# A change to a kernel

A Trainium2 kernel in raw Bass. Each change is traced through the code before it is run; then its result is given, and at the end why.

## The inputs

From the reference program:

~~~python
kernel_name = 'mk_adaln_d2_jaxref_r8_a2eda2'
~~~

The reference program's inputs, by name, type and shape:

~~~text
L0_attn_tokens: float32 [32, 256, 128]
L0_attn_norm_w: float32 [128]
L0_attn_Wq: float32 [128, 1024]
L0_attn_Wkv: float32 [128, 1024]
L0_attn_Wout: float32 [512, 128]
L0_attn_q_gamma: float32 [16, 64]
L0_attn_k_gamma: float32 [8, 64]
L0_ffn_gate_w: float32 [16, 128]
L0_ffn_bias_e: float32 [16]
L0_ffn_up_w: float32 [16, 64, 128]
L0_ffn_down_w: float32 [16, 128, 64]
L0_ffn_shared_up: float32 [256, 128]
L0_ffn_shared_down: float32 [128, 256]
L0_c: float32 [32, 128]
L0_wmod: float32 [128, 768]
L1_attn_W_DQ: float32 [128, 32]
L1_attn_W_UQ: float32 [32, 128]
L1_attn_W_QR: float32 [32, 64]
L1_attn_W_DKV: float32 [128, 32]
L1_attn_W_UK: float32 [32, 128]
L1_attn_W_UV: float32 [32, 128]
L1_attn_W_KR: float32 [128, 4]
L1_attn_W_O: float32 [128, 128]
L1_ffn_w1_w: float32 [512, 128]
L1_ffn_w1_s: float32 [512]
L1_ffn_w2_w: float32 [512, 128]
L1_ffn_w2_s: float32 [512]
L1_ffn_h1_w: float32 [512, 512]
L1_ffn_h1_s: float32 [512]
L1_ffn_h2_w: float32 [512, 512]
L1_ffn_h2_s: float32 [512]
L1_ffn_w3_w: float32 [128, 512]
L1_ffn_w3_s: float32 [128]
L1_c: float32 [32, 128]
L1_wmod: float32 [128, 768]
~~~

## The kernel

This version passes the check below. Parts that the changes do not touch are left out, as marked.

~~~python
from contextlib import ExitStack
import numpy as np
import concourse.bass as bass
from concourse import mybir
F32 = mybir.dt.float32
F16 = mybir.dt.float16
I32 = mybir.dt.int32
ALU = mybir.AluOpType
ACT = mybir.ActivationFunctionType
AX = mybir.AxisListType
P = 128
B, N, D = 32, 256, 128
TT = N // P
TILES = B * TT
LN_EPS = 1e-5
QH, KH, DH = 16, 8, 64
G2 = QH // KH
HPG = 4
GROUPS = QH // HPG
QW, KW = QH * DH, KH * DH
# ... lines 21 to 24 left out
NG, EG = 4, 4
# ... lines 26 to 30 left out
BANK = 512
# ... lines 32 to 41 left out
        def sb(name, shape, dt=F32):
            return ctx.enter_context(nc.sbuf_tensor(name, shape, dt))
# ... lines 44 to 46 left out
        self.rs = sb("rs", [P, TILES])
# ... lines 48 to 53 left out
        self.id32 = sb("id32", [P, P])
        self.id16 = sb("id16", [P, P], F16)
RSQRT_MAGIC = float(0x5F3759DF)
def ln_scales(dve, c, s_ln, at, tiles):
    rs, var, tmp, half = (x[:, tiles] for x in (c.rs, c.var, c.tmp, c.half))
# ... lines 59 to 91 left out
        last = dve.tensor_copy(c.mv[:, n * tiles:(n + 1) * tiles, :], c.agg[:, 0:tiles, :])
    last.then_inc(s_st, 1)
def setup(nc, c, ins, loads):
    with ExitStack() as ctx:
        def sb(name, shape, dt=F32):
            return ctx.enter_context(nc.sbuf_tensor(name, shape, dt))
# ... lines 98 to 113 left out
        def _(sp):
# ... lines 115 to 122 left out
        def _(gp):
# ... lines 124 to 130 left out
        def _(act):
# ... lines 132 to 135 left out
        def _(pe):
# ... lines 137 to 149 left out
        def _(dve):
            for l in range(2):
                dve.wait_ge(s_exp, l + 1)
                dve.tensor_scalar(sg[l][:, :], sg[l][:, :], 1.0, None, ALU.add).then_inc(s_sg, 1)
# ... lines 154 to 163 left out
            dve.tensor_scalar(out[:, :, :, 1, :], got[:, :, :, 1, :], 1.0, None, ALU.add)
# ... lines 165 to 172 left out
            dve.scalar_tensor_tensor(out[:, :, :, 2, :], sgn[:, :, :, :], -1.0, mag[:, :, :, :],
                                     ALU.add, ALU.mult).then_inc(s_gate, 1)
            dve.wait_ge(s_gate, 4)
ATTENTION0_LOADS = 6
def attention0_weights(nc, ctx):
    return Weights(nc, ctx, "a", wq=(D, QW), wkv=(D, 2 * KW), wo=(P, KW // P, D), nw=(D, 1), gam=(P, QW + KW),
                   gk=(P, KW))
def attention0_load(sp, w, ins):
    sp.dma_start(w["wq"][:, :], ins["L0_attn_Wq"]).then_inc(w.s_loaded, 16)
    sp.dma_start(w["wkv"][:, :], ins["L0_attn_Wkv"]).then_inc(w.s_loaded, 16)
    sp.dma_start(w["wo"][:, :, :], ins["L0_attn_Wout"].rearrange("(j p) n -> p j n", p=P)).then_inc(w.s_loaded, 16)
    sp.dma_start(w["nw"][:, :], ins["L0_attn_norm_w"].rearrange("(p a) -> p a", a=1)).then_inc(w.s_loaded, 16)
    sp.dma_start(w["gam"][:, 0:QW],
# ... lines 186 to 188 left out
def attention0(nc, c, weights):
    with ExitStack() as ctx:
        def sb(name, shape, dt=F32):
            return ctx.enter_context(nc.sbuf_tensor(name, shape, dt))
        def sem(name):
            return ctx.enter_context(nc.semaphore('a_' + name))
        wq, wkv, wo, nw, gam, gk = (weights[key] for key in ('wq', 'wkv', 'wo', 'nw', 'gam', 'gk'))
        QK = QW + KW
        VW = DH + 2
        heads = QH + KH
        MS = TT * heads
# ... lines 200 to 216 stand in the diff
        pr = [sb(f'pr{k}', [P, SC]) for k in range(2)]
        rl = [sb(f'rl{k}', [P, TT, G2]) for k in range(2)]
        on = [sb(f'on{k}', [P, TT, G2, DH]) for k in range(2)]
        as_ = sb('as', [P, TT, KW])
        at = sb('at', [P, KW // P, N])
        og = sb('og', [D, N])
        pS = ctx.enter_context(nc.psum_tensor('a_pS', [P, 3 * BANK], F32))
# ... lines 224 to 231 stand in the diff
        s_qk, s_sq, s_qg, s_ss, s_f, s_qn, s_hi, s_lo = (
            sem(x) for x in ('qk', 'sq', 'qg', 'ss', 'f', 'qn', 'hi', 'lo'))
        s_qt, s_qs, s_kt, s_ks = (sem(x) for x in ('qt', 'qs', 'kt', 'ks'))
        s_k2, s_v, s_va = (sem(x) for x in ('k2', 'v', 'va'))
        s_sc, s_th, s_pr, s_mk, s_pv, s_rl, s_on, s_as = (
            sem(x) for x in ('sc', 'th', 'pr', 'mk', 'pv', 'rl', 'on', 'as'))
        s_aT, s_at, s_o, s_og, s_oT, s_st = (sem(x) for x in ('aT', 'at', 'o', 'og', 'oT', 'st'))
        block = ctx.enter_context(nc.Block())
        @block.sync
        def _(sp):
            for n in range(B):
# ... lines 243 to 255 stand in the diff
        def pe_mean_square(pe, n):
            pe.wait_ge(s_hsq, n + 1)
            for t in range(TT):
# ... lines 259 to 298 stand in the diff
            w = wkv[:, 0:KW] if b == 2 else wq[:, b * BANK:(b + 1) * BANK]
# ... lines 300 to 344 stand in the diff
            if p == 0:
                pe.wait_ge(s_va, 2 * n + 2)
# ... lines 347 to 349 left out
            w, v = pr[g % 2], va[n % 2]
            for gg in range(G2):
                hh = p % 2 * G2 + gg
                for t in range(TT):
                    out = pO[p % 2][:, (t * G2 + gg) * VW:(t * G2 + gg + 1) * VW]
                    pe.matmul(out, w[:, hh * N + t * P:hh * N + (t + 1) * P], v[:, 0, p, :], start=True, stop=t == 0)
                last = pe.matmul(out, w[:, HPG * N + hh * P:HPG * N + (hh + 1) * P], v[:, 1, p, :], start=False, stop=True)
            last.then_inc(s_pv, 1)
# ... lines 358 to 390 stand in the diff
        def pe_out_back(pe, n):
            pe.wait_ge(s_og, n + 1)
            for t in range(TT):
                last = pe.transpose(pW[2][:, t * P:(t + 1) * P], og[:, t * P:(t + 1) * P], c.id32[:, :])
            last.then_inc(s_oT, 1)
        @block.tensor
        def _(pe):
            pe.wait_ge(s_prep, 5)
            for n in range(-3, B + 1):
                if 0 <= n < B:
# ... lines 401 to 459 stand in the diff
            if step == 0:
                dve.wait_ge(c.s_x[(n + 2) // SAMPLES_OF_LOAD], 16)
# ... lines 462 to 465 left out
            elif step == 1:
# ... lines 467 to 471 left out
            elif step == 2:
# ... lines 473 to 475 left out
                last = dve.tensor_scalar(ss[n % 2][:, LN:], ag[:, 0:TT, 1], LN_EPS, None, ALU.add)
# ... lines 477 to 480 left out
        def dve_normalise(dve, n):
            if n >= 2:
                dve.wait_ge(s_f, 9 * (n - 2) + 8)
                dve.wait_ge(s_ln, 4 * (n - 2) + 4)
            if n >= 1:
# ... lines 486 to 492 stand in the diff
            dve.wait_ge(s_ms, n + 1)
            if n >= 2:
                dve.wait_ge(s_f, 9 * n - 9)
            dve.tensor_scalar(ss[n % 2][:, MS:LN], pW[1][:, 0:TT], RMS_EPS, None, ALU.add).then_inc(s_msv, 1)
        def dve_gain(dve, n, m):
            t, b = m // 3, OF_BLOCK[m]
            if m == 0 and n == 0:
                dve.wait_ge(s_gam, 5)
            if n >= 2 and m == 0:
                dve.wait_ge(s_lo, 4 * n - 4)
            dve.wait_ge(s_sq, 6 * n + m + 1)
            cols = slice(b * BANK, (b + 1) * BANK)
            dve.tensor_tensor(qg[n % 2][:, t, cols], pW[BANK_OF[m]][:, :], gam[:, cols], ALU.mult).then_inc(s_qg, 1)
        def dve_sums(dve, n, t):
# ... lines 507 to 525 stand in the diff
                dve.wait_ge(s_f, base + 2)
                dve.tensor_tensor(a, a, s, ALU.mult).then_inc(s_f, 1)
                dve.wait_ge(s_f, base + 3)
                dve.scalar_tensor_tensor(b, a, -10.0 / 3.0, a, ALU.add, ALU.mult).then_inc(s_f, 1)
            else:
                dve.wait_ge(s_f, base + 4)
                dve.scalar_tensor_tensor(r, b, 5.0, r, ALU.add, ALU.mult).then_inc(s_f, 1)
# ... lines 533 to 535 left out
                dve.scalar_tensor_tensor(b, a, -0.375 * 0.0703125, r, ALU.mult, ALU.mult).then_inc(s_f, 1)
# ... lines 537 to 549 stand in the diff
            dve.wait_ge(s_pv, 8 * n + p + 1)
            o = pO[p % 2][:, 0:TT * G2 * VW].rearrange('p (t g w) -> p t g w', t=TT, w=VW)
            dve.reciprocal(rl[p % 2][:, :, :], o[:, :, :, DH]).then_inc(s_rl, 1)
            dve.wait_ge(s_rl, 8 * n + p + 1)
# ... lines 554 to 566 stand in the diff
        def dve_measure(dve, n, step):
            measure(dve, c, s_st, n, TT, step)
        @block.vector
        def _(dve):
            first = slice(0, 2 * TT)
# ... lines 572 to 580 left out
            dve.tensor_copy(c.mv[:, first, :], ag[:, :, :]).then_inc(s_in, 1)
# ... lines 582 to 647 stand in the diff
            dve.wait_ge(s_st, 4 * B)
            ln_scales(dve, c, s_in, 3 + LN_STEPS, slice(0, TILES))
        def act_modulate(act, n):
            act.wait_ge(s_xT, n + 1)
            if n >= 2:
                act.wait_ge(s_v, 2 * n - 2)
            act.activation(hT[n % 2][:, :], pW[1][:, 0:N], ACT.Identity, scale=c.mod[:, 0, 1, n:n + 1], bias=c.mod[:, 0, 0, n:n + 1]).then_inc(s_hT, 1)
            act.wait_ge(s_hT, n + 1)
            if n >= 1:
                act.wait_ge(s_ms, n)
            act.activation(hsq[:, :], hT[n % 2][:, :], ACT.Square).then_inc(s_hsq, 1)
# ... lines 659 to 681 stand in the diff
                act.wait_ge(s_oT, n)
            act.activation(og[:, :], pW[2][:, 0:N], ACT.Copy, scale=c.mod[:, 0, 2, n:n + 1]).then_inc(s_og, 1)
        def act_softmax(act, n, g):
            act.wait_ge(s_sc, 4 * n + g + 1)
            if n or g:
                act.wait_ge(s_pr, 4 * n + g)
            act.activation(th[:, :], pS[:, :], ACT.Tanh, scale=1.0 / SOFTCLAMP).then_inc(s_th, 1)
            act.wait_ge(s_th, 4 * n + g + 1)
            if n or g >= 2:
                act.wait_ge(s_pv, 8 * n + 2 * g - 2)
            act.activation(pr[g % 2][:, :], th[:, :], ACT.Exp, scale=SOFTCLAMP * DH ** (-0.5)).then_inc(s_pr, 1)
        def act_take_heads(act, n, t):
# ... lines 694 to 754 stand in the diff
            for part in (p[:, 0:HPG * N].rearrange('p (h i) -> p h i', i=N)[:, :, 0:P], p[:, HPG * N:].rearrange('p (h i) -> p h i', i=P)):
                last = gp.affine_select(out=part, in_=part, compare_op=ALU.is_ge, fill=0.0, base=0, pattern=[[0, HPG], [1, P]], channel_multiplier=-1)
            last.then_inc(s_mk, 1)
        def gp_sum(gp, n, p):
# ... lines 759 to 762 left out
            gp.tensor_tensor(as_[:, :, p * DH:(p + 1) * DH], o[:, :, 0, :], o[:, :, 1, :], ALU.add).then_inc(s_as, 1)
        @block.gpsimd
        def _(gp):
            gp.memset(ones[:, :], 1.0 / D).then_inc(s_prep, 1)
            for v in va:
                gp.memset(v[:, :, :, DH:VW], 1.0).then_inc(s_prep, 1)
            gp.wait_ge(weights.s_loaded, 16 * ATTENTION0_LOADS)
            gp.tensor_scalar(gam[:, 0:QW], gam[:, 0:QW], 1.0, float(DH) ** 0.5, ALU.add, ALU.mult).then_inc(s_gam, 1)
            gp.tensor_scalar(gk[:, :], gk[:, :], 1.0, None, ALU.add).then_inc(s_gam, 1)
            gp.memset(gam[:, QW:], float(DH) ** 0.5).then_inc(s_gam, 1)
            gp.wait_ge(s_gam, 3)
# ... lines 774 to 780 stand in the diff
                    gp_sum(gp, n - 1, 6)
                    gp_sum(gp, n - 1, 7)
# ... lines 783 to 805 stand in the diff
    return Weights(nc, ctx, "b", un=(P, RT + ST, D), dn=(D, (RT + ST) * P), gn=(E, D), bias=(P, E))
# ... lines 807 to 816 left out
def moe(nc, c, weights, ahead):
    with ExitStack() as ctx:
        def sb(name, shape, dt=F32):
            return ctx.enter_context(nc.sbuf_tensor('b_' + name, shape, dt))
# ... lines 821 to 826 left out
        IT = RT + ST
# ... lines 828 to 832 left out
        sel = sb('sel', [P, RT, P], F16)
        lt4 = sb('lt4', [P, NG, NG])
        xn = sb('xn', [P, T4, D])
        hT = [sb(f'hT{k}', [D, W]) for k in range(2)]
# ... lines 837 to 844 left out
        cwp = sb('cwp', [P, T4, P], F16)
        cwT = [sb(f'cwT{k}', [P, W], F16) for k in range(2)]
        r, q, a = ([sb(f'{x}{k}', [P, W]) for k in range(4)] for x in ('r', 'q', 'a'))
        og = sb('og', [D, W])
        pX, pR, pD, pB = (ctx.enter_context(nc.psum_tensor('b_p' + x, [P, BANK], F32)) for x in 'XRDB')
        pU = [ctx.enter_context(nc.psum_tensor(f'b_pU{k}', [P, BANK], F32)) for k in range(2)]
        pC = [ctx.enter_context(nc.psum_tensor(f'b_pC{k}', [P, BANK], F32)) for k in range(2)]
        s_k, s_km, s_turned, s_taken, s_ln = (sem(x) for x in ('k', 'km', 'turned', 'taken', 'ln'))
        s_xn, s_xT, s_hT, s_lg, s_ex, s_rt, s_cT, s_cw = (
            sem(x) for x in ('xn', 'xT', 'hT', 'lg', 'ex', 'rt', 'cT', 'cw'))
        s_up, s_r, s_sq, s_cb, s_a, s_dn = (sem(x) for x in ('up', 'r', 'sq', 'cb', 'a', 'dn'))
        s_og, s_oT, s_st = (sem(x) for x in ('og', 'oT', 'st'))
# ... lines 857 to 864 left out
        def _(sp):
# ... lines 866 to 919 left out
        def _(pe):
            pe.wait_ge(weights.s_loaded, 16 * MOE_LOADS)
            for m, (_, blocks) in enumerate(turns):
                if m >= len(turn_banks):
                    pe.wait_ge(s_taken, m - len(turn_banks) + 1)
                at = 0
# ... lines 926 to 969 left out
        def dve_normalise(dve, n):
            if n >= 1:
                dve.wait_ge(s_xT, n)
            for t in range(T4):
                last = normalise(dve, c, xn[:, t, :], n * T4 + t)
            last.then_inc(s_xn, 1)
# ... lines 976 to 997 left out
        def dve_group_ranks(dve, n):
# ... lines 999 to 1011 left out
            every = [x[:, :, :].rearrange('p t (g e) -> p (t g) e', e=EG) for x in (mk, sc)]
# ... lines 1013 to 1049 left out
        def dve_add(dve, n):
            dve.wait_ge(s_oT, n + 1)
            add_to_x(dve, c, s_st, n, T4, pB[:, :])
# ... lines 1053 to 1055 left out
        def _(dve):
# ... lines 1057 to 1099 left out
        def act_modulate(act, n):
            if n >= 2:
                act.wait_ge(s_up, IT * (n - 1))
            act.wait_ge(s_xT, n + 1)
            for m in range(S2):
                last = act.activation(hT[n % 2][:, m * N:(m + 1) * N], pX[:, m * N:(m + 1) * N], ACT.Identity, scale=c.mod[:, 0, 4, n * S2 + m:n * S2 + m + 1], bias=c.mod[:, 0, 3, n * S2 + m:n * S2 + m + 1])
            last.then_inc(s_hT, 1)
# ... lines 1107 to 1114 left out
        def act_square(act, n, u):
            act.wait_ge(s_r, IT * n + u + 1)
            j = u - ST
            if u < ST:
                to = a[(IT * n + u) % 4]
                if n >= 1:
                    act.wait_ge(s_dn, IT * n + u - 3)
            else:
                to = q[j % 4]
# ... lines 1124 to 1139 left out
        def _(act):
# ... lines 1141 to 1168 left out
        def _(gp):
# ... lines 1170 to 1193 left out
def attention1_weights(nc, ctx):
    HD = H1 * DC
    return Weights(nc, ctx, "c", dq=(D, LAT), dkv=(D, LAT), up=(LAT, 3 * HD + H1 * DR), kr=(D, DR), wo=(HD, D),
                   tab=(P, 2 * N))
def attention1_load(sp, w, ins):
    HD = H1 * DC
# ... lines 1200 to 1208 left out
def attention1(nc, c, weights, ahead):
    with ExitStack() as ctx:
        def sb(name, shape, dt=F32):
            return ctx.enter_context(nc.sbuf_tensor('c_' + name, shape, dt))
        def sem(name):
            return ctx.enter_context(nc.semaphore('c_' + name))
        HD = H1 * DC
        VW = 32
# ... lines 1217 to 1222 left out
        xn, hT = sb('xn', [P, TT, D]), sb('hT', [D, N])
        qk = sb('qk', [P, groups, 2 * N])
        va = [sb(f'va{k}', [P, TT, H1, VW]) for k in range(3)]
# ... lines 1226 to 1228 left out
        an, at, og = sb('an', [P, TT, H1, DC]), sb('at', [HD, N]), sb('og', [D, N])
        pS = ctx.enter_context(nc.psum_tensor('c_pS', [P, HPG, BANK], F32))
        pA, pB, pC, pD = (ctx.enter_context(nc.psum_tensor('c_p' + x, [P, BANK], F32)) for x in 'ABCD')
        s_turned, s_taken, s_wm, s_ws, s_wr, s_z, s_ln = (
            sem(x) for x in ('turned', 'taken', 'wm', 'ws', 'wr', 'z', 'ln'))
        s_xn, s_xT, s_hT, s_qk, s_ev, s_v, s_va = (sem(x) for x in ('xn', 'xT', 'hT', 'qk', 'ev', 'v', 'va'))
        s_sc, s_ex, s_cl, s_mk, s_pv, s_vu = (sem(x) for x in ('sc', 'ex', 'cl', 'mk', 'pv', 'vu'))
        s_aT, s_rl, s_nm, s_bT, s_at, s_o, s_og, s_oT, s_st = (
# ... lines 1237 to 1257 left out
        def pe_values(pe, n):
            if n >= 1:
                pe.wait_ge(s_ev, 4 * n)
            for t in range(TT):
                last = pe.matmul(pB[:, t * HD:(t + 1) * HD], hT[:, t * P:(t + 1) * P], wv[:, :], start=True, stop=True)
            last.then_inc(s_v, 1)
# ... lines 1264 to 1274 left out
        def pe_weighted_values(pe, n, half):
# ... lines 1276 to 1288 left out
        def pe_heads_back(pe, n, t):
            if t == 0:
                pe.wait_ge(s_vu, 2 * n + 2)
                if n >= 1:
                    pe.wait_ge(s_st, 4 * n - 3)
            else:
                pe.wait_ge(s_nm, 2 * n + 1)
            for g in range(groups):
                last = pe.transpose(pD[:, g * P:(g + 1) * P], vu[n % 2][:, g, t * P:(t + 1) * P], c.id32[:, :])
            last.then_inc(s_aT, 1)
# ... lines 1299 to 1312 left out
        def _(pe):
# ... lines 1314 to 1371 left out
        def dve_normalise(dve, n, t):
            dve.wait_ge(s_aT, 2 * n + t + 1)
            heads = pD[:, :].rearrange('p (h w) -> p h w', w=VW)
            if n >= 1:
                dve.wait_ge(s_nm, 2 * n)
            dve.reciprocal(rl[:, t, :], heads[:, :, DC]).then_inc(s_rl, 1)
            dve.wait_ge(s_rl, 2 * n + t + 1)
            if n >= 1:
                dve.wait_ge(s_bT, n)
            dve.tensor_tensor(an[:, t, :, :], heads[:, :, 0:DC], rl[:, t, :].unsqueeze(2).broadcast_to((P, H1, DC)), ALU.mult).then_inc(s_nm, 1)
        def dve_add(dve, n):
            dve.wait_ge(s_oT, n + 1)
            add_to_x(dve, c, s_st, n, TT, pD[:, 0:N])
# ... lines 1385 to 1387 left out
        def _(dve):
# ... lines 1389 to 1435 left out
        def act_modulate(act, n):
            act.wait_ge(s_xT, n + 1)
            if n >= 1:
                act.wait_ge(s_qk, 4 * n)
            act.activation(hT[:, :], pA[:, 0:N], ACT.Identity, scale=c.mod[:, 1, 1, n:n + 1], bias=c.mod[:, 1, 0, n:n + 1]).then_inc(s_hT, 1)
# ... lines 1441 to 1450 left out
        def act_take_heads(act, n):
            act.wait_ge(s_bT, n + 1)
            if n >= 1:
                act.wait_ge(s_o, n)
            act.activation(at[:, :], pD[:, 0:N], ACT.Copy).then_inc(s_at, 1)
# ... lines 1456 to 1506 left out
def mlp_weights(nc, ctx):
# ... lines 1508 to 1510 left out
    for key in ("w1", "w2", "h1", "h2", "w3"):
        w.tensors[key + "16"] = ctx.enter_context(nc.sbuf_tensor(f"d_{key}16", list(w[key].shape), F16))
# ... lines 1513 to 1525 left out
def mlp(nc, c, weights, s_halved, out):
    with ExitStack() as ctx:
        def sb(name, shape, dt=F32):
            return ctx.enter_context(nc.sbuf_tensor('d_' + name, shape, dt))
# ... lines 1530 to 1551 left out
        pA, pB, pD, pX = (ctx.enter_context(nc.psum_tensor('d_p' + x, [P, BANK], F32)) for x in 'ABDX')
# ... lines 1553 to 1558 left out
        s_xn, s_xT, s_hf, s_hh, s_hx = (sem(x) for x in ('xn', 'xT', 'hf', 'hh', 'hx'))
        s_in, s_th, s_gf, s_uf, s_uh, s_a1 = (sem(x) for x in ('in', 'th', 'gf', 'uf', 'uh', 'a1'))
        s_m2, s_g2, s_h2, s_a2, s_m3, s_g3, s_h3, s_a3 = (sem(x) for x in ('m2', 'g2', 'h2', 'a2', 'm3', 'g3', 'h3', 'a3'))
        s_o, s_og, s_oT, s_st, s_out = (sem(x) for x in ('o', 'og', 'oT', 'st', 'out'))
# ... lines 1563 to 1689 left out
        def dve_add(dve, n):
            dve.wait_ge(s_oT, n + 1)
            xt = c.x[:, n * T4:(n + 1) * T4, :]
            dve.tensor_tensor(xt, xt, pX[:, :].rearrange('p (t d) -> p t d', t=T4), ALU.add).then_inc(s_st, 1)
# ... lines 1694 to 1744 left out
        def act_modulate(act, n):
            if n >= 1:
                act.wait_ge(s_hh, n)
            if n >= 1:
                act.wait_ge(s_hx, n)
            act.wait_ge(s_xT, n + 1)
            for m in range(S2):
                last = act.activation(hf[:, m * N:(m + 1) * N], pX[:, m * N:(m + 1) * N], ACT.Identity, scale=c.mod[:, 1, 4, n * S2 + m:n * S2 + m + 1], bias=c.mod[:, 1, 3, n * S2 + m:n * S2 + m + 1])
            last.then_inc(s_hf, 1)
# ... lines 1754 to 1765 left out
        def act_hi(act, n, j):
            act.wait_ge(s_uf, 4 * n + j + 1)
            if j == 0:
                if n >= 1:
                    act.wait_ge(s_m2, 4 * n)
            act.activation(a1[:, j, 0, :], uf[j % 2][:, :], ACT.Copy).then_inc(s_uh, 1)
# ... lines 1772 to 1848 left out
~~~

## The check

Each version is built for the chip and then run in the instruction-level simulator with its race detector on. The run must end, and the outputs must be finite and agree with the reference within bounds. A version can fail by a data race, a semaphore race, a deadlock, NaN or inf, wrong values, a read of memory that it has not written, or a refusal by the build. The simulator fills memory that was never written with NaN and refuses most reads of bytes that still belong to an earlier tile.

## Change 1, to the kernel above

~~~diff
--- before.py
+++ after.py
@@ -200,17 +200,20 @@
         LN = MS + TT
         SC = HPG * (N + P)
         PAIRS = KH
-        qp, kp = sb('qp', [P, TT, QH, 2 * DH], F16), sb('kp', [P, TT, KH, 2 * DH], F16)
-        qs = [sb(f'qs{k}', [P, QH, N], F16) for k in range(2)]
+        S4, SQ = P // 32, QH * 32
+        qp, kp = sb('qp', [P, TT, S4, SQ], F16), sb('kp', [P, TT, KH, 2 * DH], F16)
+        qt = sb('qt', [P, TT, S4, SQ], F16)
+        qs = [sb(f'qs{k}', [P, TT * S4, SQ], F16) for k in range(2)]
         k1 = [sb(f'k1{k}', [P, KH, N], F16) for k in range(2)]
         k2 = [sb(f'k2{k}', [P, KH, N], F16) for k in range(2)]
         ones = sb('ones', [P, 1])
         xn, hsq = sb('xn', [P, TT, D]), sb('hsq', [D, N])
         hT = [sb(f'hT{k}', [D, N]) for k in range(2)]
-        sq = sb('sq', [P, QK])
+        sq = sb('sq', [P, TT, QK])
         qg = [sb(f'qg{k}', [P, TT, QK]) for k in range(2)]
         ss = [sb(f'ss{k}', [P, LN + TT]) for k in range(2)]
-        rr, t1, t2 = (sb(x, [P, LN + TT]) for x in ('rr', 'rt1', 'rt2'))
+        rr = [sb(f'rr{k}', [P, LN + TT]) for k in range(2)]
+        t1, t2 = (sb(x, [P, LN + TT]) for x in ('rt1', 'rt2'))
         st, ag = sb('st', [P, 2 * TT, 6]), sb('ag', [P, 2 * TT, 2])
         va = [sb(f'va{k}', [P, TT, KH, VW]) for k in range(2)]
         th = sb('th', [P, SC])
@@ -224,8 +227,7 @@
         pO = [ctx.enter_context(nc.psum_tensor(f'a_pO{k}', [P, BANK], F32)) for k in range(2)]
         pW = [ctx.enter_context(nc.psum_tensor(f'a_pW{k}', [P, BANK], F32)) for k in range(3)]
         OF_BLOCK = (0, 1, 2, 0, 1, 2)
-        BANK_OF = (0, 1, 2, 1, 0, 2)
-        QT_BANK = (1, 0, 0, 2)
+        BANK_OF = (0, 1, 0, 1, 2, 0)
         SAMPLES_OF_LOAD = B // X_LOADS
         s_prep, s_gam, s_in, s_ln = (sem(x) for x in ('prep', 'gam', 'in', 'ln'))
         s_xn, s_xT, s_hT, s_hsq, s_ms, s_msv = (sem(x) for x in ('xn', 'xT', 'hT', 'hsq', 'ms', 'msv'))
@@ -243,13 +245,19 @@
                 k = n % 2
                 if n >= 2:
                     sp.wait_ge(s_sc, 4 * (n - 1))
+                sp.wait_ge(s_qt, 2 * n + 2)
+                for j in range(S4):
+                    for g in range(S4):
+                        sp.dma_start(qs[k][32 * g:32 * (g + 1), j::S4, :], qt[32 * j:32 * (j + 1), :, g, :]).then_inc(s_qs, 16)
                 sp.wait_ge(s_ks, 2 * n + 2)
                 sp.dma_start(k2[k][0:DH, :, :], k1[k][DH:P, :, :]).then_inc(s_k2, 16)
                 sp.dma_start(k2[k][DH:P, :, :], k1[k][0:DH, :, :]).then_inc(s_k2, 16)
         def pe_transpose_x(pe, n):
             pe.wait_ge(s_xn, n + 1)
-            if n >= 1:
-                pe.wait_ge(s_qg, 6 * n - 2)
+            if n >= 2:
+                pe.wait_ge(s_va, 2 * n - 2)
+            elif n:
+                pe.wait_ge(s_qg, 4)
             for t in range(TT):
                 last = pe.transpose(pW[1][:, t * P:(t + 1) * P], xn[:, t, :], c.id32[:, :])
             last.then_inc(s_xT, 1)
@@ -259,40 +267,35 @@
                 last = pe.matmul(pW[1][:, t:t + 1], hsq[:, t * P:(t + 1) * P], ones[:, :], start=True, stop=True)
             last.then_inc(s_ms, 1)
         def pe_values(pe, n, t):
-            if t == 0:
-                if n >= 1:
-                    pe.wait_ge(s_qs, 4 * n)
-                else:
-                    pe.wait_ge(s_qg, 6)
+            if t:
+                pe.wait_ge(s_ks, 2 * n + 1)
             elif n + 1 < B:
-                pe.wait_ge(s_qg, 6 * n + 7)
+                pe.wait_ge(s_qg, 6 * n + 12)
             else:
-                pe.wait_ge(s_qs, 4 * n - 1)
-            pe.matmul(pW[(2, 0)[t]][:, :], hT[n % 2][:, t * P:(t + 1) * P], wkv[:, KW:2 * KW], start=True, stop=True).then_inc(s_v, 1)
+                pe.wait_ge(s_at, 2 * n - 4)
+            pe.matmul(pW[t][:, :], hT[n % 2][:, t * P:(t + 1) * P], wkv[:, KW:2 * KW], start=True, stop=True).then_inc(s_v, 1)
         def pe_project_qk(pe, n, m):
             if m == 0:
                 pe.wait_ge(s_hT, n + 1)
-                if n >= 2:
-                    pe.wait_ge(s_qs, 4 * n - 5)
+                if n >= 4:
+                    pe.wait_ge(s_at, 2 * n - 6)
+                elif n >= 2:
+                    pe.wait_ge(s_va, 2 * n - 3)
                 elif n:
-                    pe.wait_ge(s_qg, 5)
+                    pe.wait_ge(s_qg, 6)
             elif m == 1:
                 pe.wait_ge(s_msv, n + 1)
             elif m == 2:
-                if n:
-                    pe.wait_ge(s_va, 2 * n - 1)
+                pe.wait_ge(s_qg, 6 * n + 1)
             elif m == 3:
-                if n:
-                    pe.wait_ge(s_qs, 4 * n - 3)
-                else:
-                    pe.wait_ge(s_qg, 2)
+                pe.wait_ge(s_qg, 6 * n + 2)
             elif m == 4:
-                if n:
-                    pe.wait_ge(s_qs, 4 * n - 2)
-                else:
-                    pe.wait_ge(s_qg, 1)
-            elif n >= 3:
-                pe.wait_ge(s_st, 4 * n - 11)
+                if n >= 4:
+                    pe.wait_ge(s_st, 4 * n - 15)
+                elif n >= 2:
+                    pe.wait_ge(s_ks, 2 * n - 2)
+                elif n:
+                    pe.wait_ge(s_qg, 5)
             else:
                 pe.wait_ge(s_qg, 6 * n + 3)
             t, b = m // 3, OF_BLOCK[m]
@@ -300,45 +303,29 @@
             pe.matmul(pW[BANK_OF[m]][:, :], hT[n % 2][:, t * P:(t + 1) * P], w, start=True, stop=True).then_inc(s_qk, 1)
         def pe_turn_k(pe, n, t):
             pe.wait_ge(s_lo, 4 * n + t + 1)
-            if n >= 2:
-                pe.wait_ge(s_at, 2 * n - 3 + t)
-            elif t:
-                pe.wait_ge(s_va, 2 * n + 2)
+            if n + 1 < B:
+                pe.wait_ge(s_qg, 6 * n + 10 + t)
+            elif t == 0:
+                pe.wait_ge(s_va, 2 * n)
             else:
-                pe.wait_ge(s_qg, 6 * n + 8)
-            out = pW[1 - t][:, :].bitcast(F16)
+                pe.wait_ge(s_st, 4 * n - 11)
+            out = pW[1 + t][:, :].bitcast(F16)
             for p in range(KH):
                 last = pe.transpose(out[:, p * P:(p + 1) * P], kp[:, t, p, :], c.id16[:, :])
             last.then_inc(s_kt, 1)
-        def pe_turn_q(pe, n, i):
-            j, t = i // 2, i % 2
-            if j == 0:
-                pe.wait_ge(s_lo, 4 * n + 2 + t + 1)
-                pe.wait_ge(s_ks, 2 * n + t + 1)
-            elif n + 1 < B:
-                pe.wait_ge(s_qg, 6 * n + 11 + t)
-            elif t == 0:
-                pe.wait_ge(s_qs, 4 * n + 2)
-            else:
-                pe.wait_ge(s_st, 4 * n - 7)
-            out = pW[QT_BANK[i]][:, :].bitcast(F16)
-            for h in range(KH):
-                last = pe.transpose(out[:, h * P:(h + 1) * P], qp[:, t, j * KH + h, :], c.id16[:, :])
-            last.then_inc(s_qt, 1)
         def pe_scores(pe, n, g):
             k = n % 2
             if g == 0:
-                pe.wait_ge(s_qs, 4 * n + 2)
+                pe.wait_ge(s_qs, 256 * (n + 1))
                 pe.wait_ge(s_k2, 32 * (n + 1))
-            elif g == 2:
-                pe.wait_ge(s_qs, 4 * n + 4)
             if n or g:
                 pe.wait_ge(s_th, 4 * n + g)
             for hh in range(0, HPG, G2):
                 h = g * HPG + hh
                 for out, keys in ((pS[:, hh * N:(hh + G2) * N], 0), (pS[:, HPG * N + hh * P:HPG * N + (hh + G2) * P], 1)):
+                    moving = qs[k][:, keys * S4:, h * 32:(h + G2) * 32].rearrange('p j (h i) -> p h j i', h=G2)
                     for first, kk in ((True, k1[k]), (False, k2[k])):
-                        last = pe.matmul(out, kk[:, h // G2, keys * P:(keys + 1) * P], qs[k][:, h:h + G2, keys * P:N], start=first, stop=not first)
+                        last = pe.matmul(out, kk[:, h // G2, keys * P:(keys + 1) * P], moving, start=first, stop=not first)
             last.then_inc(s_sc, 1)
         def pe_weighted_values(pe, n, p):
             g = p // 2
@@ -358,33 +345,19 @@
         def pe_heads_back(pe, n, t):
             if t == 0:
                 pe.wait_ge(s_as, 8 * n + 8)
-                if n + 3 < B:
-                    pe.wait_ge(s_qg, 6 * n + 20)
-                elif n + 3 == B:
-                    pe.wait_ge(s_qg, 6 * B - 2)
-                elif n + 2 == B:
-                    pe.wait_ge(s_qs, 4 * B - 3)
+                if n + 2 < B:
+                    pe.wait_ge(s_ks, 2 * n + 6)
                 else:
-                    pe.wait_ge(s_at, 2 * n - 1)
+                    pe.wait_ge(s_st, 4 * n - 3)
             elif n + 2 < B:
-                pe.wait_ge(s_va, 2 * n + 6)
-            elif n + 2 == B:
-                pe.wait_ge(s_qs, 4 * B - 1)
+                pe.wait_ge(s_va, 2 * n + 5)
             else:
                 pe.wait_ge(s_at, 2 * n)
             for j in range(KW // P):
-                last = pe.transpose(pW[1 - t][:, j * P:(j + 1) * P], as_[:, t, j * P:(j + 1) * P], c.id32[:, :])
+                last = pe.transpose(pW[(2, 0)[t]][:, j * P:(j + 1) * P], as_[:, t, j * P:(j + 1) * P], c.id32[:, :])
             last.then_inc(s_aT, 1)
         def pe_out_project(pe, n):
             pe.wait_ge(s_at, 2 * n + 2)
-            if n + 3 < B:
-                pe.wait_ge(s_qg, 6 * n + 21)
-            elif n + 3 == B:
-                pe.wait_ge(s_va, 2 * B - 1)
-            elif n + 2 == B:
-                pe.wait_ge(s_qs, 4 * B)
-            else:
-                pe.wait_ge(s_st, 4 * n - 3)
             for j in range(KW // P):
                 last = pe.matmul(pW[2][:, 0:N], wo[:, j, :], at[:, j, :], start=j == 0, stop=j == KW // P - 1)
             last.then_inc(s_o, 1)
@@ -401,59 +374,46 @@
                     pe_scores(pe, n, 0)
                 if 0 <= n - 1 < B:
                     pe_weighted_values(pe, n - 1, 6)
+                    pe_weighted_values(pe, n - 1, 7)
                 if 0 <= n + 2 < B:
-                    pe_mean_square(pe, n + 2)
-                if 0 <= n < B:
-                    pe_turn_q(pe, n, 2)
-                if 0 <= n - 1 < B:
-                    pe_weighted_values(pe, n - 1, 7)
-                if 0 <= n < B:
-                    pe_turn_q(pe, n, 3)
-                if 0 <= n + 2 < B:
-                    pe_project_qk(pe, n + 2, 0)
-                    pe_project_qk(pe, n + 2, 1)
+                    for m in range(2, 6):
+                        pe_project_qk(pe, n + 2, m)
                 if 0 <= n < B:
                     pe_scores(pe, n, 1)
                     pe_weighted_values(pe, n, 0)
                 if 0 <= n + 1 < B:
-                    pe_values(pe, n + 1, 0)
+                    pe_turn_k(pe, n + 1, 0)
                 if 0 <= n < B:
                     pe_weighted_values(pe, n, 1)
                 if 0 <= n + 1 < B:
+                    pe_turn_k(pe, n + 1, 1)
+                    pe_values(pe, n + 1, 0)
                     pe_values(pe, n + 1, 1)
-                if 0 <= n - 1 < B:
-                    pe_heads_back(pe, n - 1, 0)
-                if 0 <= n + 2 < B:
-                    pe_project_qk(pe, n + 2, 2)
                 if 0 <= n < B:
                     pe_scores(pe, n, 2)
                     pe_weighted_values(pe, n, 2)
                 if 0 <= n - 1 < B:
+                    pe_heads_back(pe, n - 1, 0)
+                if 0 <= n < B:
+                    pe_weighted_values(pe, n, 3)
+                if 0 <= n - 1 < B:
                     pe_heads_back(pe, n - 1, 1)
-                if 0 <= n < B:
-                    pe_weighted_values(pe, n, 3)
+                if 0 <= n + 3 < B:
+                    pe_transpose_x(pe, n + 3)
                 if 0 <= n - 1 < B:
                     pe_out_project(pe, n - 1)
-                if 0 <= n + 1 < B:
-                    pe_turn_k(pe, n + 1, 0)
-                    pe_turn_k(pe, n + 1, 1)
                 if 0 <= n < B:
                     pe_scores(pe, n, 3)
                     pe_weighted_values(pe, n, 4)
-                if 0 <= n + 1 < B:
-                    pe_turn_q(pe, n + 1, 0)
+                if 0 <= n + 3 < B:
+                    pe_mean_square(pe, n + 3)
                 if 0 <= n < B:
                     pe_weighted_values(pe, n, 5)
-                if 0 <= n + 1 < B:
-                    pe_turn_q(pe, n + 1, 1)
                 if 0 <= n - 1 < B:
                     pe_out_back(pe, n - 1)
-                if 0 <= n + 2 < B:
-                    pe_project_qk(pe, n + 2, 3)
-                    pe_project_qk(pe, n + 2, 4)
-                    pe_project_qk(pe, n + 2, 5)
                 if 0 <= n + 3 < B:
-                    pe_transpose_x(pe, n + 3)
+                    pe_project_qk(pe, n + 3, 0)
+                    pe_project_qk(pe, n + 3, 1)
         def dve_ln(dve, n, step):
             if n + 2 >= B:
                 return
@@ -486,7 +446,7 @@
                 dve.wait_ge(s_xT, n)
             for t in range(TT):
                 tile = n * TT + t
-                scale = c.rs[:, tile:tile + 1] if n < 2 else rr[:, LN + t:LN + t + 1]
+                scale = c.rs[:, tile:tile + 1] if n < 2 else rr[n % 2][:, LN + t:LN + t + 1]
                 last = dve.tensor_scalar(xn[:, t, :], c.x[:, tile, :], c.mv[:, tile, 0:1], scale, ALU.subtract, ALU.mult)
             last.then_inc(s_xn, 1)
         def dve_mean_square(dve, n):
@@ -507,19 +467,18 @@
             dve.wait_ge(s_sq, 6 * n + 3 * (t + 1))
             if t == 0 and n >= 2:
                 dve.wait_ge(s_f, 9 * n - 9)
-            dve.tensor_reduce(ss[n % 2][:, t * heads:(t + 1) * heads], sq[:, :].rearrange('p (h d) -> p h d', d=DH), AX.X, ALU.add).then_inc(s_ss, 1)
+            dve.tensor_reduce(ss[n % 2][:, t * heads:(t + 1) * heads], sq[:, t, :].rearrange('p (h d) -> p h d', d=DH), AX.X, ALU.add).then_inc(s_ss, 1)
         def dve_factors(dve, n, part):
             base = 9 * n
-            s, r, a, b = (x[:, :] for x in (ss[n % 2], rr, t1, t2))
+            s, r, a, b = (x[:, :] for x in (ss[n % 2], rr[n % 2], t1, t2))
             if part == 0:
                 dve.wait_ge(s_ss, 2 * n + 2)
                 dve.wait_ge(s_msv, n + 1)
                 dve.wait_ge(s_ln, min(4 * n + 3, 4 * (B - 2)))
-                if n >= 1:
-                    dve.wait_ge(s_va, 2 * n)
-                    dve.wait_ge(s_qn, 2 * n)
-                if n >= 0:
-                    dve.wait_ge(s_xn, min(n + 2, B))
+                if n >= 2:
+                    dve.wait_ge(s_va, 2 * n - 2)
+                    dve.wait_ge(s_qn, 2 * n - 2)
+                dve.wait_ge(s_xn, min(n + 1, B))
                 dve.tensor_scalar(r.bitcast(I32), s.bitcast(I32), -0.5, RSQRT_MAGIC, ALU.mult, ALU.add).then_inc(s_f, 1)
                 dve.wait_ge(s_f, base + 1)
                 dve.tensor_tensor(a, r, r, ALU.mult).then_inc(s_f, 1)
@@ -537,13 +496,13 @@
                 dve.wait_ge(s_f, base + 7)
                 dve.scalar_tensor_tensor(r, b, 0.5625, r, ALU.add, ALU.mult).then_inc(s_f, 1)
                 dve.wait_ge(s_f, base + 8)
-                every = rr[:, 0:MS].rearrange('p (t h) -> p t h', t=TT)
-                rms = rr[:, MS:LN].unsqueeze(2).broadcast_to((P, TT, heads))
+                every = rr[n % 2][:, 0:MS].rearrange('p (t h) -> p t h', t=TT)
+                rms = rr[n % 2][:, MS:LN].unsqueeze(2).broadcast_to((P, TT, heads))
                 dve.scalar_tensor_tensor(every, rms, 1e12, every, ALU.mult, ALU.min).then_inc(s_f, 1)
         def dve_norm(dve, n, t):
             dve.wait_ge(s_f, 9 * n + 9)
             dve.wait_ge(s_qg, 6 * n + 3 * t + 3)
-            r = rr[:, t * heads:(t + 1) * heads].unsqueeze(2).broadcast_to((P, heads, DH))
+            r = rr[n % 2][:, t * heads:(t + 1) * heads].unsqueeze(2).broadcast_to((P, heads, DH))
             q = qg[n % 2][:, t, :].rearrange('p (h d) -> p h d', d=DH)
             dve.tensor_tensor(q, q, r, ALU.mult).then_inc(s_qn, 1)
         def dve_outputs(dve, n, p):
@@ -554,13 +513,11 @@
             if n or p >= 2:
                 dve.wait_ge(s_as, 8 * n + p - 1)
             dve.tensor_tensor(on[p % 2][:, :, :, :], o[:, :, :, 0:DH], rl[p % 2][:, :, :].unsqueeze(3).broadcast_to((P, TT, G2, DH)), ALU.mult).then_inc(s_on, 1)
-        def dve_take_q(dve, n, i):
-            j, t = i // 2, i % 2
-            dve.wait_ge(s_qt, 4 * n + i + 1)
-            if i == 0 and n >= 2:
-                dve.wait_ge(s_sc, 4 * n - 4)
-            out = qs[n % 2][:, j * KH:(j + 1) * KH, t * P:(t + 1) * P]
-            dve.tensor_copy(out, pW[QT_BANK[i]][:, :].bitcast(F16).rearrange('p (h i) -> p h i', i=P)).then_inc(s_qs, 1)
+        def dve_turn_q(dve, n, t):
+            dve.wait_ge(s_lo, 4 * n + 2 + t + 1)
+            if n >= 1 and t == 0:
+                dve.wait_ge(s_qs, 256 * n)
+            dve.transpose(qt[:, t, :, :].rearrange('p g r -> p (g r)'), qp[:, t, :, :].rearrange('p g r -> p (g r)')).then_inc(s_qt, 1)
         def dve_add(dve, n):
             dve.wait_ge(s_oT, n + 1)
             add_to_x(dve, c, s_st, n, TT, pW[2][:, 0:N])
@@ -582,66 +539,60 @@
             dve.wait_ge(s_in, 3)
             ln_scales(dve, c, s_in, 3, first)
             for n in range(-3, B + 1):
-                if 0 <= n + 1 < B:
-                    dve_gain(dve, n + 1, 5)
-                    dve_sums(dve, n + 1, 1)
+                if 0 <= n + 2 < B:
+                    dve_ln(dve, n + 2, 0)
                 if 0 <= n - 1 < B:
                     dve_outputs(dve, n - 1, 6)
                 if 0 <= n + 2 < B:
-                    dve_mean_square(dve, n + 2)
-                if 0 <= n < B:
-                    dve_take_q(dve, n, 2)
+                    dve_gain(dve, n + 2, 2)
+                    dve_ln(dve, n + 2, 1)
+                if 0 <= n - 1 < B:
+                    dve_outputs(dve, n - 1, 7)
+                if 0 <= n + 2 < B:
+                    dve_gain(dve, n + 2, 3)
+                    dve_sums(dve, n + 2, 0)
+                    dve_gain(dve, n + 2, 4)
+                    dve_ln(dve, n + 2, 2)
+                    dve_gain(dve, n + 2, 5)
+                    dve_ln(dve, n + 2, 3)
                 if 0 <= n + 1 < B:
-                    dve_factors(dve, n + 1, 0)
-                if 0 <= n - 1 < B:
-                    dve_outputs(dve, n - 1, 7)
-                if 0 <= n < B:
-                    dve_take_q(dve, n, 3)
+                    dve_turn_q(dve, n + 1, 0)
+                if 0 <= n < B:
+                    dve_outputs(dve, n, 0)
+                if 0 <= n + 2 < B:
+                    dve_sums(dve, n + 2, 1)
                 if 0 <= n + 1 < B:
-                    dve_factors(dve, n + 1, 1)
+                    dve_turn_q(dve, n + 1, 1)
                 if 0 <= n + 2 < B:
-                    dve_gain(dve, n + 2, 0)
-                if 0 <= n + 1 < B:
-                    dve_norm(dve, n + 1, 0)
-                if 0 <= n + 2 < B:
-                    dve_gain(dve, n + 2, 1)
-                if 0 <= n < B:
-                    dve_outputs(dve, n, 0)
-                if 0 <= n + 1 < B:
-                    dve_norm(dve, n + 1, 1)
+                    dve_factors(dve, n + 2, 0)
                 if 0 <= n < B:
                     dve_outputs(dve, n, 1)
                 if 0 <= n + 2 < B:
-                    dve_ln(dve, n + 2, 0)
-                    dve_gain(dve, n + 2, 2)
-                    dve_ln(dve, n + 2, 1)
-                    dve_sums(dve, n + 2, 0)
+                    dve_factors(dve, n + 2, 1)
+                if 0 <= n + 3 < B:
+                    dve_normalise(dve, n + 3)
                 if 0 <= n < B:
                     dve_outputs(dve, n, 2)
                 if 0 <= n + 2 < B:
-                    dve_ln(dve, n + 2, 2)
+                    dve_norm(dve, n + 2, 0)
                 if 0 <= n < B:
                     dve_outputs(dve, n, 3)
                 if 0 <= n + 2 < B:
-                    dve_ln(dve, n + 2, 3)
+                    dve_norm(dve, n + 2, 1)
                 if 0 <= n < B:
                     dve_outputs(dve, n, 4)
-                if 0 <= n + 1 < B:
-                    dve_take_q(dve, n + 1, 0)
+                if 0 <= n + 3 < B:
+                    dve_mean_square(dve, n + 3)
                 if 0 <= n < B:
                     dve_outputs(dve, n, 5)
-                if 0 <= n + 1 < B:
-                    dve_take_q(dve, n + 1, 1)
+                if 0 <= n - 1 < B:
+                    dve_add(dve, n - 1)
                 if 0 <= n + 3 < B:
-                    dve_normalise(dve, n + 3)
-                if 0 <= n - 1 < B:
-                    dve_add(dve, n - 1)
-                if 0 <= n + 2 < B:
-                    dve_gain(dve, n + 2, 3)
+                    dve_gain(dve, n + 3, 0)
                 if 0 <= n - 1 < B:
                     dve_measure(dve, n - 1, 1)
-                if 0 <= n + 2 < B:
-                    dve_gain(dve, n + 2, 4)
+                if 0 <= n + 3 < B:
+                    dve_gain(dve, n + 3, 1)
                 if 0 <= n - 1 < B:
                     dve_measure(dve, n - 1, 2)
                     dve_measure(dve, n - 1, 3)
@@ -659,23 +610,25 @@
         def act_square_qk(act, n, m):
             t, b = m // 3, OF_BLOCK[m]
             act.wait_ge(s_qk, 6 * n + m + 1)
-            if b == 0 and (n or t):
-                act.wait_ge(s_ss, 2 * n + t)
-            act.activation(sq[:, b * BANK:(b + 1) * BANK], pW[BANK_OF[m]][:, :], ACT.Square).then_inc(s_sq, 1)
+            if b == 0 and n:
+                act.wait_ge(s_ss, 2 * n + t - 1)
+            act.activation(sq[:, t, b * BANK:(b + 1) * BANK], pW[BANK_OF[m]][:, :], ACT.Square).then_inc(s_sq, 1)
+        def halves(n, u, t):
+            if u:
+                return tuple(qp[:, t, g:g + S4 // 2, :].rearrange('p g (h i) -> p h g i', i=32) for g in (0, S4 // 2)) + (
+                    qg[n % 2][:, t, 0:QW].rearrange('p (h g i) -> p h g i', g=S4 // 2, i=32),)
+            return kp[:, t, :, 0:DH], kp[:, t, :, DH:], qg[n % 2][:, t, QW:].rearrange('p (h d) -> p h d', d=DH)
         def act_hi(act, n, u, t):
             act.wait_ge(s_qn, 2 * n + t + 1)
             if n >= 1:
-                if u:
-                    act.wait_ge(s_qt, 4 * n - 1 + t)
-                else:
-                    act.wait_ge(s_kt, 2 * n - 1 + t)
-            to, x = ((kp, qg[n % 2][:, t, QW:]), (qp, qg[n % 2][:, t, 0:QW]))[u]
-            act.activation(to[:, t, :, 0:DH], x.rearrange('p (h d) -> p h d', d=DH), ACT.Copy).then_inc(s_hi, 1)
+                act.wait_ge((s_kt, s_qt)[u], 2 * n - 1 + t)
+            hi, _, x = halves(n, u, t)
+            act.activation(hi, x, ACT.Copy).then_inc(s_hi, 1)
         def act_take_k(act, n, t):
             act.wait_ge(s_kt, 2 * n + t + 1)
             if t == 0 and n >= 2:
                 act.wait_ge(s_sc, 4 * n - 4)
-            act.activation(k1[n % 2][:, :, t * P:(t + 1) * P], pW[1 - t][:, :].bitcast(F16).rearrange('p (h i) -> p h i', i=P), ACT.Copy).then_inc(s_ks, 1)
+            act.activation(k1[n % 2][:, :, t * P:(t + 1) * P], pW[1 + t][:, :].bitcast(F16).rearrange('p (h i) -> p h i', i=P), ACT.Copy).then_inc(s_ks, 1)
         def act_gate(act, n):
             act.wait_ge(s_o, n + 1)
             if n >= 1:
@@ -694,61 +647,56 @@
             if t == 0 and n >= 1:
                 act.wait_ge(s_o, n)
             act.wait_ge(s_aT, 2 * n + t + 1)
-            act.activation(at[:, :, t * P:(t + 1) * P], pW[1 - t][:, :].rearrange('p (j i) -> p j i', i=P), ACT.Copy).then_inc(s_at, 1)
+            act.activation(at[:, :, t * P:(t + 1) * P], pW[(2, 0)[t]][:, :].rearrange('p (j i) -> p j i', i=P), ACT.Copy).then_inc(s_at, 1)
         def act_take_values(act, n, t):
             if t == 0:
                 if n >= 2:
                     act.wait_ge(s_pv, 8 * n - 8)
                 act.wait_ge(s_f, 9 * n + 8)
             act.wait_ge(s_v, 2 * n + t + 1)
-            act.activation(va[n % 2][:, t, :, 0:DH], pW[(2, 0)[t]][:, :].rearrange('p (h d) -> p h d', d=DH), ACT.Copy, scale=rr[:, MS + t:MS + t + 1]).then_inc(s_va, 1)
+            act.activation(va[n % 2][:, t, :, 0:DH], pW[t][:, :].rearrange('p (h d) -> p h d', d=DH), ACT.Copy, scale=rr[n % 2][:, MS + t:MS + t + 1]).then_inc(s_va, 1)
         @block.scalar
         def _(act):
             act.wait_ge(weights.s_loaded, 16 * ATTENTION0_LOADS)
             for w in (wq, wkv):
                 act.activation(w[:, :], w[:, :], ACT.Copy, scale=nw[:, 0:1]).then_inc(s_prep, 1)
             for n in range(-3, B + 1):
-                if 0 <= n + 2 < B:
-                    act_modulate(act, n + 2)
                 if 0 <= n < B:
                     act_softmax(act, n, 0)
                 if 0 <= n + 2 < B:
-                    act_square_qk(act, n + 2, 0)
-                    act_square_qk(act, n + 2, 1)
+                    for m in range(2, 6):
+                        act_square_qk(act, n + 2, m)
                 if 0 <= n < B:
                     act_softmax(act, n, 1)
                 if 0 <= n + 1 < B:
+                    act_take_k(act, n + 1, 0)
+                    act_take_k(act, n + 1, 1)
                     act_take_values(act, n + 1, 0)
-                    act_hi(act, n + 1, 0, 0)
                     act_take_values(act, n + 1, 1)
+                if 0 <= n < B:
+                    act_softmax(act, n, 2)
                 if 0 <= n - 1 < B:
                     act_take_heads(act, n - 1, 0)
-                if 0 <= n + 1 < B:
-                    act_hi(act, n + 1, 0, 1)
+                    act_take_heads(act, n - 1, 1)
+                if 0 <= n + 3 < B:
+                    act_modulate(act, n + 3)
                 if 0 <= n + 2 < B:
-                    act_square_qk(act, n + 2, 2)
-                if 0 <= n + 1 < B:
-                    act_hi(act, n + 1, 1, 0)
-                if 0 <= n < B:
-                    act_softmax(act, n, 2)
-                if 0 <= n - 1 < B:
-                    act_take_heads(act, n - 1, 1)
-                if 0 <= n + 1 < B:
-                    act_take_k(act, n + 1, 0)
-                    act_hi(act, n + 1, 1, 1)
-                    act_take_k(act, n + 1, 1)
+                    act_hi(act, n + 2, 0, 0)
+                    act_hi(act, n + 2, 0, 1)
                 if 0 <= n - 1 < B:
                     act_gate(act, n - 1)
                 if 0 <= n < B:
                     act_softmax(act, n, 3)
                 if 0 <= n + 2 < B:
-                    act_square_qk(act, n + 2, 3)
-                    act_square_qk(act, n + 2, 4)
-                    act_square_qk(act, n + 2, 5)
+                    act_hi(act, n + 2, 1, 0)
+                    act_hi(act, n + 2, 1, 1)
+                if 0 <= n + 3 < B:
+                    act_square_qk(act, n + 3, 0)
+                    act_square_qk(act, n + 3, 1)
         def gp_lo(gp, n, u, t):
             gp.wait_ge(s_hi, 4 * n + 2 * u + t + 1)
-            to, x = ((kp, qg[n % 2][:, t, QW:]), (qp, qg[n % 2][:, t, 0:QW]))[u]
-            gp.tensor_tensor(to[:, t, :, DH:2 * DH], x.rearrange('p (h d) -> p h d', d=DH), to[:, t, :, 0:DH], ALU.subtract).then_inc(s_lo, 1)
+            hi, lo, x = halves(n, u, t)
+            gp.tensor_tensor(lo, x, hi, ALU.subtract).then_inc(s_lo, 1)
         def gp_mask(gp, n, g):
             gp.wait_ge(s_pr, 4 * n + g + 1)
             p = pr[g % 2]
@@ -774,7 +722,7 @@
             gq = gam[:, 0:QW].rearrange('p (h g d) -> p h g d', g=G2, d=DH)
             for g in range(G2):
                 gp.tensor_tensor(gq[:, :, g, :], gq[:, :, g, :], gk[:, :].rearrange('p (h d) -> p h d', d=DH), ALU.mult).then_inc(s_gam, 1)
-            for n in range(-1, B + 1):
+            for n in range(-2, B + 1):
                 if 0 <= n < B:
                     gp_mask(gp, n, 0)
                 if 0 <= n - 1 < B:
@@ -783,23 +731,24 @@
                 if 0 <= n < B:
                     gp_mask(gp, n, 1)
                     gp_sum(gp, n, 0)
-                if 0 <= n + 1 < B:
-                    gp_lo(gp, n + 1, 0, 0)
-                if 0 <= n < B:
                     gp_sum(gp, n, 1)
-                if 0 <= n + 1 < B:
-                    gp_lo(gp, n + 1, 0, 1)
-                    gp_lo(gp, n + 1, 1, 0)
-                if 0 <= n < B:
                     gp_mask(gp, n, 2)
                     gp_sum(gp, n, 2)
+                if 0 <= n + 2 < B:
+                    gp_lo(gp, n + 2, 0, 0)
+                if 0 <= n < B:
                     gp_sum(gp, n, 3)
-                if 0 <= n + 1 < B:
-                    gp_lo(gp, n + 1, 1, 1)
+                if 0 <= n + 2 < B:
+                    gp_lo(gp, n + 2, 0, 1)
                 if 0 <= n < B:
                     gp_mask(gp, n, 3)
+                if 0 <= n + 2 < B:
+                    gp_lo(gp, n + 2, 1, 0)
+                if 0 <= n < B:
                     gp_sum(gp, n, 4)
                     gp_sum(gp, n, 5)
+                if 0 <= n + 2 < B:
+                    gp_lo(gp, n + 2, 1, 1)
 MOE_LOADS = 6
 def moe_weights(nc, ctx):
     RT, ST = E * EI // P, SI // P
~~~

### Trace

1. The hunks in diff order.
 - Buffers: `qp` becomes [P,2,4,512] F16, `qt` is new with the same shape, and `qs[k]` becomes [P,8,512]. `sq` gains a TT axis and `rr` becomes two buffers. `BANK_OF` becomes (0,1,0,1,2,0), and `QT_BANK` goes.
 - SP: 16 DMAs per sample from `qt` to `qs`, on `s_qs`.
 - PE: new waits in transpose_x, values, project_qk, turn_k, heads_back and out_project. turn_q is removed and scores read a new moving pattern. The loop is reordered.
 - DVE: `rr[n % 2]`, factor waits, and `dve_turn_q` replacing take_q. The loop is reordered.
 - ACT and Pool: `halves`, new banks, and reordered loops. Pool starts at -2.

2. Layout. Does the new q path give the same operand? `halves` puts dim 32g+i of head h at `qp[token, t, g, h*32+i]`, with hi in g=0,1 and lo in g=2,3. The Trainium skill's VectorE page says the transpose handles independent 32×32 blocks. So `qt[32j+i, t, g, h*32+r]` holds token 32j+r, dim 32g+i. The DMA `qs[k][32 * g:32 * (g + 1), j::S4, :]` has shape [32,2,512] on both sides and lands it at `qs[32g+i, 4t+j, h*32+r]`. The moving view is p h j i with 2·8·32 = 512 columns for keys=0 and 2·4·32 = 256 for keys=1, in token order t·128+32j+r. The 128 rows are hi then lo, as in `k1`, so the products are the old ones.

3. Operands. Each new view has a partition dim and at most three free dims, partitions come from dim 0, and DMA partition steps stay in dim 0. The transpose is 128×2048, both multiples of 32, F16, SBUF to SBUF. Pool touches only SBUF.

4. `s_qs`. Can the increments of two samples mix? Each sample adds 16·16 = 256. Sample 1's DMAs wait `s_qt` >= 4, which needs `dve_turn_q(1,0)`, and that waited `s_qs` >= 256. So only one sample is in flight, and PE's `256 * (n + 1)` is met only by complete sets. The same wait protects `qt` against being overwritten. `qs[k]` is protected by SP's `s_sc` >= 4(n-1), all scores of n-2.

5. `qp`/`kp` reuse: `act_hi` waits `2 * n - 1 + t` on `s_qt` or `s_kt`, exactly turn(n-1,t). `s_hi` and `s_lo` counts 4n+2u+t+1 need order (0,0),(0,1),(1,0),(1,1). ACT and Pool both issue that. `qg` gain(n,0) waits `s_lo` 4n-4, all of n-2.

6. `sq` half t: `s_ss` 2n+t-1 is sums(n-1,t). `rr[n%2]`: factors(n) waits `s_va` 2n-2 and `s_qn` 2n-2, both for n-2. It also waits `s_xn` n+1, which is normalise(n), the reader of the LN columns from factors(n-2). `t1` and `t2` stay single. Their first write comes after `s_f` >= 9n+1, so the former set has finished.

7. Bank pW[0]: proj2(n+2), proj5(n+2), val0(n+1), hb1(n-1), proj0(n+3).
 - proj2(n) waits gain(n,0), count 6n+1. proj5 waits 6n+3.
 - val0(n) waits 6n+12. For n=31 it waits `s_at` 58 = take_heads(27,·) complete; head 28 belongs to iteration 29, and val0(31) to iteration 30. The last prior hb1 is therefore hb1(28), whose count is 2·28+2 = 58. The naming of 27 is corrected: 58 is sample 28.
 - hb1(m) waits `s_va` 2m+5 = val0(m+2). For m=30 and 31 it waits 2m, the previous hb1.
 - proj0(n) waits `s_at` 2n-6 for n>=4, `s_va` 2n-3 for n=2,3, and `s_qg` 6 for n=1. Each names the preceding user.

8. Bank pW[1]: proj3(n+2), k0(n+1), val1(n+1), xT(n+3), ms(n+3), proj1(n+3).
 - Waits: 6n+2; 6n+10 = gain(n+1,3); `s_ks` 2n+1; `s_va` 2n-2; `s_hsq`; `s_msv`.
 - Ends: k0(31) waits `s_va` 62 = val1(30), and xT(1) waits `s_qg` 4 = proj3(0)'s gain.

9. Bank pW[2]: proj4(n+2), k1(n+1), hb0(n-1), out_project, out_back.
 - proj4(n) waits `s_st` 4n-15 = add(n-4). For n=2,3 it waits `s_ks` 2n-2 = k1(n-2). For n=1 it waits `s_qg` 5.
 - k1(31) waits `s_st` 113 = add(28).
 - hb0(m) waits `s_ks` 2m+6. For m=30 and 31 it waits 4m-3 = add(m-1).
 - out_project's removed wait guarded a bank now covered by `s_at` 2n+2.

10. Prologue. At n=-3: normalise, transpose, mean square, proj 0,1 for sample 0. At -2: proj 2..5, factors(0), norm(0), hi(0), and Pool's lo(0) from its new -2. At -1: turn_k(0), turn_q(0), values(0). normalise(2) at -1 needs `s_f` 8, given at -2; samples 0 and 1 use `c.rs`.

11. Cycles in a middle trip, n=10. DVE turn_q(11,0) needs lo(11) and the DMAs of sample 10, whose sources ended in trip 9. PE turn_k(11,0) needs gain(12,3), which needs ACT squares after softmax(10,0). hb1(9) now follows wv(10,3). That needs outputs(10,1) and mask(10,1), neither behind a sum of sample 10. Even if the omitted line in `gp_sum` makes sum(10,0) wait for hb1(9), mask(10,1) is ahead of it on Pool and outputs(10,1) needs only sums of sample 9. hi(12,0,0) needs norm after outputs(10,2), whose wv precedes out_project. Pool's lo(12,0,0) before sum(10,3) needs only that hi. gain(13,0) needs lo(11), done in trip 9. No cycle appears.

12. Tail: trips 31 and 32 skip samples beyond 31. factors(31) uses `s_ln` 120 and `s_xn` 32, both reached. The unwritten-stat question for `ss[:, LN:]` closes because ln(28) and ln(29) filled both buffers.

13. Space: `qt` adds 8192 bytes and the `sq` half 6144. The total cannot be formed, because weights and shared tensors allocated ahead are partly omitted. Attention's own printed buffers come to about 133 KB, its weights to about 18 KB, and x would take 32 KB if it holds 64 F32 tiles. That leaves some room below the limit of 208 KiB.

14. Weighing: every moved bank user names its immediate predecessor, ends included. The riskiest new access is the block transpose with its reshuffling DMAs, closed by `dve.wait_ge(s_qs, 256 * n)` and `sp.wait_ge(s_qt, 2 * n + 2)`. The remaining doubt is the unseen space total and omitted waits. The forecast is a pass.

Verdict before the run: it passes the check (chance of passing: 83 in 100).

### Result

The version passed the check. It also gave the right result on a Trainium2 chip.

## Why change 1 passed

A near version deadlocked:

~~~text
DeadlockException: Deadlock detected!
simulate(): machine quiescent with 28 timeline(s) still parked — deadlock:
  core 0 I-10121: parked on SemWait { wait: SyncWait { sync_type: semaphore, id: 135, ant_name: Some("a_ss"), wait_mode: sem_ge_imm, wait_value: Some(1), wait_reg: None }, receive_overhead_ns: 8 }
  core 0 I-12505: parked on SemWait { wait: SyncWait { sync_type: semaphore, id: 138, ant_name: Some("a_hi"), wait_mode: sem_ge_imm, wait_value: Some(1), wait_reg: None }, receive_overhead_ns: 35 }
[cut]
~~~

From that version to this one:

~~~diff
--- before.py
+++ after.py
@@ -210,5 +210,5 @@
         xn, hsq = sb('xn', [P, TT, D]), sb('hsq', [D, N])
         hT = [sb(f'hT{k}', [D, N]) for k in range(2)]
-        sq = sb('sq', [P, QK])
+        sq = sb('sq', [P, TT, QK])
         qg = [sb(f'qg{k}', [P, TT, QK]) for k in range(2)]
         ss = [sb(f'ss{k}', [P, LN + TT]) for k in range(2)]
@@ -468,5 +468,5 @@
             if t == 0 and n >= 2:
                 dve.wait_ge(s_f, 9 * n - 9)
-            dve.tensor_reduce(ss[n % 2][:, t * heads:(t + 1) * heads], sq[:, :].rearrange('p (h d) -> p h d', d=DH), AX.X, ALU.add).then_inc(s_ss, 1)
+            dve.tensor_reduce(ss[n % 2][:, t * heads:(t + 1) * heads], sq[:, t, :].rearrange('p (h d) -> p h d', d=DH), AX.X, ALU.add).then_inc(s_ss, 1)
         def dve_factors(dve, n, part):
             base = 9 * n
@@ -611,7 +611,7 @@
             t, b = m // 3, OF_BLOCK[m]
             act.wait_ge(s_qk, 6 * n + m + 1)
-            if b == 0 and (n or t):
-                act.wait_ge(s_ss, 2 * n + t)
-            act.activation(sq[:, b * BANK:(b + 1) * BANK], pW[BANK_OF[m]][:, :], ACT.Square).then_inc(s_sq, 1)
+            if b == 0 and n:
+                act.wait_ge(s_ss, 2 * n + t - 1)
+            act.activation(sq[:, t, b * BANK:(b + 1) * BANK], pW[BANK_OF[m]][:, :], ACT.Square).then_inc(s_sq, 1)
         def halves(n, u, t):
             if u:
~~~

The riskiest place is the squares of the second token tile. On the vector engine `dve_gain(dve, n + 2, 3)` now stands before `dve_sums(dve, n + 2, 0)`. That gain waits `s_sq` 6n+m+1, which is 4 for sample 0 and m=3.

The near version had one `sq`. Its m=3 square (b=0, t=1) waited `s_ss` 2n+t = 1 before overwriting the buffer. Only `dve_sums(0,0)` gives that 1, and it sits behind the gain waiting for this same square. The message names this wait: `a_ss`, value 1. The wait on `a_hi`, value 1, likely belongs to `gp_lo(0,0,0)`, starved downstream. The gain's own park is not in the shown part.

This version gives each t its own half, `sq[:, t, ...]`. The square waits `2 * n + t - 1`, which is `dve_sums(n-1,t)`, and sample 0 has no wait on `s_ss`. For m=3 that count is 2n, `dve_sums(n-1,1)`, issued a trip earlier; for m=0 it is 2n-1, `dve_sums(n-1,0)`, issued earlier in the same trip. The halves also keep unread squares from being overwritten.

In the kernel before the change, `dve_gain(dve, n + 2, 3)` came after `dve_sums(dve, n + 2, 0)`, so one `sq` sufficed. The deciding rule comes from the code: a queue runs in order, and an engine's wait must not need an increment queued behind an instruction that needs that wait's result.

The trace in hindsight. Step 6 comes nearest. It rightly reads `s_ss` 2n+t-1 as `dve_sums(n-1,t)`, but tests only reuse of the data. Steps 10 and 11 never walk the loop of square, gain 3 and sums 0, so "No cycle appears" was right without covering the main risk.

One false step: step 1 puts "new waits in" `pe_out_project`. It gains none; four branch waits are removed and only `s_at` 2n+2 stays, as step 9 says.

Step 11 relies on left-out lines for `wv(10,3)` needing `outputs(10,1)` and for the `gp_sum` wait. Step 13 could form no total. The pass settles that space sufficed and no omitted wait deadlocked in the simulator; the chip run gave right values.

To carry over. When a change reorders consumers on one queue around a shared buffer, check on the first sample that the producer's reuse wait is not met by an instruction queued behind one that needs that producer's next output.
